# A change to a kernel

A Trainium2 kernel in raw Bass. Each change is traced through the code before it is run; then its result is given, and at the end why.

## The inputs

From the reference program:

~~~python
kernel_name = 'mk_flamingo_gated_d2_seqx_r4_da77c8'
~~~

The reference program's inputs, by name, type and shape:

~~~text
x: float32 [4, 512, 512]
fside_BxS2xS2_0: float32 [4, 512, 512]
ctx_1024: float32 [4, 512, 256]
fside_BxSx2_0: float32 [4, 512, 2]
g_xattn: float32 [2]
g_ffn: float32 [2]
L0_ffn_gate_w: float32 [8, 512]
L0_ffn_gate_b: float32 [8]
L0_ffn_W1: float32 [8, 256, 512]
L0_ffn_W2: float32 [8, 512, 256]
L0_ffn_W3: float32 [8, 256, 512]
L0_ffn_Ws1: float32 [256, 512]
L0_ffn_Ws2: float32 [512, 256]
L0_ffn_Ws3: float32 [256, 512]
L1_xattn_Wq: float32 [512, 512]
L1_xattn_Wkv: float32 [256, 1024]
L1_xattn_Wout: float32 [512, 512]
L1_xattn_bout: float32 [512]
L1_ffn_router_w: float32 [8, 512]
L1_ffn_w1: float32 [8, 512, 128]
L1_ffn_w2: float32 [8, 128, 512]
L1_ffn_w3: float32 [8, 512, 128]
~~~

## The kernel

This version passes the check below. Parts that the changes do not touch are left out, as marked.

~~~python
import math
from contextlib import ExitStack, contextmanager
import numpy as np
import concourse.bass as bass
from concourse import mybir
P = 128
F32 = mybir.dt.float32
BF16 = mybir.dt.bfloat16
F16 = mybir.dt.float16
I32 = mybir.dt.int32
U32 = mybir.dt.uint32
ALU = mybir.AluOpType
# ... lines 13 to 19 left out
HEAD = 16
PAIR_SWAP = [i ^ 1 for i in range(32)]
class Chain:
    def __init__(self, eng, sem, base=0):
        self.eng, self.sem, self.base, self.n = eng, sem, base, 0
    def step(self, ins):
        ins.then_inc(self.sem, 1)
        self.n += 1
    def wait(self):
        self.eng.wait_ge(self.sem, self.base + self.n)
@contextmanager
def signals(nc, prefix):
    held = []
    def sem(name):
        held.append(nc.alloc_semaphore(f"{prefix}{name}"))
        return held[-1]
    yield sem
    with nc.Block() as block:
        @block.gpsimd
        def _(pool):
            pool.dma_reset()
            numbers = sorted(one.num for one in held)
            starts = [n for n in numbers if n - 1 not in numbers]
            for first in starts:
                last = first
                while last + 1 in numbers:
                    last += 1
                pool.sem_clear(range(first, last + 1))
    for one in held:
        nc.release_semaphore(one)
def flamingo_gated_stack(nc, x, fside_sq, ctx, fside_pos, g_xattn, g_ffn, gate_w, gate_b, W1, W2, W3,
                         Ws1, Ws2, Ws3, Wq, Wkv, Wout, bout, router_w, w1, w2, w3, out, upto=9):
    NB, S, D = x.shape
    TB = S // P
    NT = NB * TB
    DC = D // P
    I0 = ctx.shape[2]
    with ExitStack() as top:
        X = top.enter_context(nc.sbuf_tensor("X", [P, NT, D], F32))
        identf = top.enter_context(nc.sbuf_tensor("identf", [P, P], F32))
        identb = top.enter_context(nc.sbuf_tensor("identb", [P, P], BF16))
        tg = top.enter_context(nc.sbuf_tensor("tg", [P, 4], F32))
        ln_eps = top.enter_context(nc.sbuf_tensor("ln_eps", [P, 1], F32))
        PS = top.enter_context(nc.psum_tensor("PS", [P, 8, 512], F32))
        tables = nc.dram_tensor("rope_tables", (NB, P, 2, S), F32).ap()
        k_raw = nc.dram_tensor("k_raw", (NB * DC, P, S), F32).ap()
        k_parts = nc.dram_tensor("k_parts", (NB, 3, D, S), BF16).ap()
        v_dram = nc.dram_tensor("v_units", (NB, DC, P, TB, (P // HEAD) * 2 * HEAD), F32).ap()
        l0_xattn(nc, X, PS, identf, identb, tg, ln_eps, x, fside_sq, ctx, g_xattn, g_ffn, fside_pos, Wkv, tables, k_raw, v_dram)
# ... lines 69 to 77 stand in the diff
             tables_dram, k_raw, v_dram):
    NB, S, D = x.shape
    TB, DC = S // P, D // P
    I0 = ctx.shape[2]
    IC = I0 // P
    with ExitStack() as s:
        def sb(name, shape, dt=F32):
            return s.enter_context(nc.sbuf_tensor(name, shape, dt))
        sem = s.enter_context(signals(nc, "l0_"))
        class Linear:
            def __init__(self, n, k, xin, win, banks):
# ... lines 89 to 139 left out
        side = SideJobs(nc, sb, sem, PS, identf, ctx, fside_pos, Wkv, tables_dram, k_raw, v_dram)
# ... lines 141 to 149 left out
        steps = sem("vector_steps")
# ... lines 151 to 160 left out
        block = s.enter_context(nc.Block())
        @block.sync
        def _(sp):
            sp.dma_start(X[:, 0:TB, :], x_v[:, 0:TB, :]).then_inc(x_loaded[0], 16)
            sp.dma_start(guw[:], fside_v[0]).then_inc(up.w_loaded, 16)
            sp.dma_start(dw[:], ctx_v[0]).then_inc(down.w_loaded, 16)
            sp.dma_start(gates[:, 0:2], g_xattn.partition_broadcast(P)).then_inc(gates_loaded, 16)
            sp.dma_start(gates[:, 2:4], g_ffn.partition_broadcast(P)).then_inc(gates_loaded, 16)
            side.sync_start(sp)
            sp.dma_start(X[:, TB:, :], x_v[:, TB:, :]).then_inc(x_loaded[1], 16)
            with sp.Fori(1, NB) as b:
                sp.wait_ge(up.scales_ready, b)
                sp.dma_start(guw[:], fside_v[bass.ds(b, 1)].rearrange("a p t d -> p (a t) d")).then_inc(up.w_loaded, 16)
                side.sync_load(sp, b)
                sp.wait_ge(down.scales_ready, b)
                sp.dma_start(dw[:], ctx_v[bass.ds(b, 1)].rearrange("a p t d -> p (a t) d")).then_inc(down.w_loaded, 16)
                side.sync_store(sp, b - 1)
            side.sync_store(sp, NB - 1)
            side.sync_end(sp)
        @block.gpsimd
        def _(pool):
            pool.memset(identf[:], 0.0).then_inc(consts_ready, 1)
            pool.memset(identb[:], 0.0).then_inc(consts_ready, 1)
            pool.memset(ln_eps[:], LN_EPS).then_inc(consts_ready, 1)
            pool.wait_ge(consts_ready, 3)
            for m in (identf, identb):
                pool.affine_select(out=m[:], in_=m[:], compare_op=ALU.not_equal, fill=1.0, base=0,
                                   pattern=[[-1, P]], channel_multiplier=1).then_inc(consts_ready, 1)
            side.pool(pool)
# ... lines 190 to 235 left out
        def _(pe):
            pe.wait_ge(consts_ready, 5)
            side.tensor_start(pe)
            def batch(b, first, last):
                pe_linear(pe, b, up, (0, 1, 2, 3), first)
                pe_linear(pe, b, down, (4, 5, 6, 7), first)
                side.tensor_end(pe, b)
            batches(pe, batch)
# ... lines 244 to 260 left out
        def _(act):
            act.wait_ge(gates_loaded, 32)
            nc.scalar.activation(tg[:], gates[:], ACT.Tanh).then_inc(tg_ready, 1)
            act.wait_ge(consts_ready, 5)
            side.scalar_start(act)
            def root(b):
                act.wait_ge(var_ready, b + 1)
                nc.scalar.activation(sd[:], mv[:, :, 1], ACT.Sqrt, bias=ln_eps[:]).then_inc(sd_ready, 1)
            def batch(b, first, last):
                act_linear(act, b, up, (0, 1, 2), first)
                side.scalar(act, b, 3, first)
                for t in range(TB):
                    act.wait_ge(hs_ready, b * TB + t + 1)
                    nc.scalar.activation(silu_g[:, t, :], hs[:, t, 0:I0], ACT.Silu).then_inc(silu_ready, 1)
                act_linear(act, b, down, (4, 5, 6), first)
                if not last:
                    root(b + 1)
                side.scalar(act, b, 7, first)
            root(0)
            batches(act, batch)
        def vector_scales(v, b, L, ch, meanwhile=(None, None)):
# ... lines 282 to 287 left out
            ch.wait()
            ch.step(nc.vector.tensor_scalar(L.amax[:], L.amax[:], QUANT_EPS, None, ALU.max))
            ch.wait()
            ch.step(nc.vector.reciprocal(L.inv_w[:], L.amax[:, L.kc:]))
            ch.wait()
            nc.vector.tensor_tensor(L.ratio[:], L.amax[:, 0:L.kc], L.inv_w[:], ALU.mult).then_inc(L.ratio_ready, 1)
            v.wait_ge(L.root_ready, b + 1)
            ch.step(nc.vector.tensor_scalar(L.s_col[:], L.root[:], QUANT_EPS, None, ALU.max))
            ch.wait()
# ... lines 297 to 300 left out
            ch.wait()
            ch.step(nc.vector.tensor_reduce(L.row_max[:, 0:4], L.xs[:], AX.X, ALU.max, apply_absolute_value=True))
            ch.step(nc.vector.tensor_reduce(L.row_max[:, 4:8], L.ws[:], AX.X, ALU.max, apply_absolute_value=True))
            ch.wait()
            ch.step(nc.vector.tensor_scalar(L.scale[:], L.row_max[:], QUANT_EPS, 1.0 / QMAX, ALU.max, ALU.mult))
            ch.wait()
# ... lines 307 to 310 left out
            ch.wait()
# ... lines 312 to 323 left out
        def _(v):
            v.wait_ge(x_loaded[0], 16)
            STATS, SCALES, Y = TB + 1, 14, TB - 1
            def rows(b, t):
                return X[:, bass.ds(b * TB + t, 1), :].rearrange("p a d -> p (a d)")
            def norm_steps(b):
# ... lines 330 to 333 left out
                def normalize():
                    ch.wait()
# ... lines 336 to 341 left out
                    ch.wait()
# ... lines 343 to 347 left out
            def batch(b, first, last):
# ... lines 349 to 352 left out
                for t in range(TB):
                    v.wait_ge(up.product_done, b * TB + t + 1)
                    nc.vector.scalar_tensor_tensor(hs[:, t, :], PS[:, t, :], up.scale[:, t:t + 1], up.wsc_row[:],
                                                   ALU.mult, ALU.mult).then_inc(hs_ready, 1)
# ... lines 357 to 370 left out
                nc.vector.scalar_tensor_tensor(xb.rearrange("p t d -> p (t d)"), y[:].rearrange("p t d -> p (t d)"),
                                               tg[:, 0:1], xb.rearrange("p t d -> p (t d)"), ALU.mult, ALU.add).then_inc(x_updated, 1)
# ... lines 373 to 379 left out
class Moe:
    def __init__(self, name, tokens, experts, inner, dt):
        self.name, self.E, self.I, self.dt = name, experts, inner, dt
        self.IC = inner // P
        self.NT = tokens // P
        self.tiles = -(-(2 * self.NT + experts - 1) // (2 * UNROLL)) * 2 * UNROLL
UNROLL = 4
class Weights:
    FILLS, RING = 6, 4
    def __init__(self, nc, sb, sem, PS, identf, W13, W2, W1_d, W2_d, W3_d, Ws1, Ws2, Ws3):
        self.nc, self.PS, self.identf, self.W13, self.W2 = nc, PS, identf, W13, W2
        self.E, self.I, self.D = W1_d.shape
        self.IC, self.DC = self.I // P, self.D // P
        assert self.DC + self.IC == self.FILLS and 2 * self.I == 512
        self.raw13 = sb("raw13", [P, 2 * self.IC, self.D])
        self.raw2 = sb("raw2", [P, self.DC, self.I])
        self.loaded13, self.loaded2 = sem("loaded13"), sem("loaded2")
        self.filled, self.taken = sem("filled"), sem("fill_taken")
        rows = "(t p) d -> p t d"
        self.sources = [(Ws1.rearrange(rows, p=P), Ws3.rearrange(rows, p=P), Ws2.rearrange(rows, p=P))]
        self.sources += [(W1_d[e].rearrange(rows, p=P), W3_d[e].rearrange(rows, p=P), W2_d[e].rearrange(rows, p=P))
                         for e in range(self.E)]
# ... lines 402 to 420 left out
        for m, block in enumerate(blocks):
# ... lines 422 to 425 left out
        which = (n - 1) % (self.E + 1)
# ... lines 427 to 429 left out
def moe_front(nc, X, PS, identf, ln_eps, moe, router_w, before, ones_b, gate_b, softmax_first, weights, pos,
              tile_set, token_of, xn_dram, shared=None, load_weights=None):
    NB, TB = moe.NT // 4, 4
    D = X.shape[2]
    DC, E, I, IC = D // P, moe.E, moe.I, moe.IC
    with ExitStack() as s:
        def sb(name, shape, dt=F32):
            return s.enter_context(nc.sbuf_tensor(f"{moe.name}r_{name}", shape, dt))
        sem = s.enter_context(signals(nc, f"{moe.name}_"))
# ... lines 439 to 450 left out
        gate_b_row = sb("gate_b", [P, E])
# ... lines 452 to 466 left out
        steps = sem("norm_steps")
        xn_v = xn_dram.rearrange("(b t p) d -> b p t d", p=P, t=TB)
        router = Router(nc, sb, sem, PS[:, 4, :], moe, before, ones_b, logits, gate_b_row, softmax_first, weights, pos,
                        tile_set, token_of, xh[:].rearrange("p t d -> p (t d)").bitcast(F16))
        if shared:
            W13, W2, tgate, raw = shared
            turned = Weights(nc, sb, sem, PS, identf, W13, W2, *raw)
# ... lines 474 to 506 left out
        block = s.enter_context(nc.Block())
        @block.sync
        def _(sp):
            sp.dma_start(rw[:], router_w).then_inc(rw_loaded, 16)
            if gate_b is not None:
                sp.dma_start(gate_b_row[:], gate_b.partition_broadcast(P)).then_inc(gb_loaded, 16)
                sp.wait_ge(gb_loaded, 16)
            if shared:
                turned.sync(sp)
            else:
                for b in range(NB):
                    store(sp, b)
                sp.wait_ge(xn_stored, 16 * NB)
        @block.vector
        def _(v):
            ch = Chain(v, steps)
            def norm(b):
                for t in range(TB):
                    ch.step(nc.vector.bn_stats(stats[:, t, :], X[:, b * TB + t, :]))
                ch.wait()
# ... lines 527 to 531 left out
                ch.wait()
# ... lines 533 to 566 left out
        def _(act):
# ... lines 568 to 572 left out
            def root(b):
                act.wait_ge(var_ready, b + 1)
                nc.scalar.activation(sd[:], mv[:, :, 1], ACT.Sqrt, bias=ln_eps[:]).then_inc(sd_ready, 1)
# ... lines 576 to 593 left out
            def take_z(j):
# ... lines 595 to 597 left out
                nc.scalar.activation(Z[j % TB][:], PS[:, 7, :], ACT.Copy, scale=tgate).then_inc(z_ready, 1)
            def tile(j):
# ... lines 600 to 603 left out
                nc.scalar.copy(UP[j % 2][:], PS[:, 5, I:2 * I]).then_inc(silu_ready, 1)
# ... lines 605 to 609 left out
                nc.scalar.copy(HT[j % 2][:].rearrange("p c n -> p (c n)"), PS[:, 6, 0:I]).then_inc(HT_ready, 1)
# ... lines 611 to 613 left out
        def _(pool):
            router.pool_start(pool)
            if shared:
                store(pool, 0)
            def gate(j):
                pool.wait_ge(silu_ready, j + 1)
                if j >= 2:
                    pool.wait_ge(h_turned, j - 1)
                nc.gpsimd.tensor_tensor(H[j % 2][:], SG[j % 2][:], UP[j % 2][:], ALU.mult).then_inc(gated, 1)
            if load_weights:
                load_weights(pool)
            if shared:
                for b in range(NB):
                    if b < LAST:
                        store(pool, b + 1)
                    for t in range(TB):
                        gate(b * TB + t)
                pool.wait_ge(xn_stored, 16 * NB)
        @block.tensor
        def _(pe):
# ... lines 634 to 688 left out
class Router:
    def __init__(self, nc, sb, sem, bank, moe, before, ones_b, logits, gate_b_row, softmax_first, weights, pos,
                 tile_set, token_of, onehot):
        self.nc, self.bank, self.moe, self.before, self.ones_b, self.logits = nc, bank, moe, before, ones_b, logits
        self.gate_b_row, self.softmax_first, self.weights, self.pos = gate_b_row, softmax_first, weights, pos
        self.tile_set, self.token_of = tile_set, token_of
        E, NT, R = moe.E, moe.NT, moe.tiles
        by_tile = self.by_tile = [P, NT, E]
        self.top = sb("top", [P, 2, NT])
# ... lines 698 to 734 left out
        self.steps = sem("route_steps")
# ... lines 736 to 740 left out
    def pool_start(self, pool):
        moe = self.moe
# ... lines 743 to 745 left out
        pool.iota(self.tile_iota[:], pattern=[[1, moe.tiles]], base=0, channel_multiplier=0, **exact).then_inc(self.iotas_ready, 1)
# ... lines 747 to 757 left out
    def scalar_place(self, act):
        act.wait_ge(self.placed, 1)
        self.nc.scalar.copy(self.token_of[:], self.bank[:, 0:self.moe.tiles]).then_inc(self.token_of_ready, 1)
# ... lines 761 to 768 left out
    def tensor(self, pe):
# ... lines 770 to 773 left out
        self.nc.tensor.matmul(self.bank[:, n:2 * n], self.ones_b[:], m, start=True, stop=True).then_inc(self.ranks_done, 1)
    def vector(self, v):
        nc, E, NT, R = self.nc, self.moe.E, self.moe.NT, self.moe.tiles
        ch = Chain(v, self.steps)
        def do(ins):
            ch.step(ins)
            ch.wait()
# ... lines 781 to 788 left out
        if self.softmax_first:
            do(nc.vector.tensor_reduce(self.top[:, 0, :], self.logits[:], AX.X, ALU.max))
            nc.vector.tensor_tensor(self.rank[:], self.logits[:], over_e(self.top[:, 0, :]), ALU.subtract).then_inc(self.shifted, 1)
# ... lines 792 to 810 left out
        else:
            v.wait_ge(self.mask_ready, 1)
            nc.vector.tensor_tensor(self.first[:], self.top[:, 1, :], self.top[:, 0, :], ALU.subtract).then_inc(self.shifted, 1)
# ... lines 814 to 842 left out
        ch.wait()
# ... lines 844 to 848 left out
        ch.wait()
        nc.vector.tensor_copy(self.pos[:], self.posf[:]).then_inc(self.slots_ready, 1)
# ... lines 851 to 856 left out
class KeyRotation:
    LAG = 1
    STEPS = 7
    def __init__(self, nc, sb, sem, k_raw, tables_dram, k_parts):
        self.nc, self.k_raw, self.tables_dram, self.k_parts = nc, k_raw, tables_dram, k_parts
        self.NB, _, _, self.S = tables_dram.shape
        self.units = k_raw.shape[0]
        self.DC = self.units // self.NB
        self.tab = sb("rotation", [P, self.NB, 2, self.S])
        self.raw = [sb(f"k_raw{k}", [P, 1, self.S]) for k in range(2)]
        self.swapped = sb("k_swapped", [P, 1, self.S])
        self.parts = [sb(f"k_parts{k}", [P, 3, self.S], BF16) for k in range(2)]
        self.tab_loaded = sem("rotation_loaded")
        self.raw_loaded = [sem(f"k_raw_loaded{k}") for k in range(2)]
        self.cut = sem("k_cut")
        self.parts_stored = [sem(f"k_parts_stored{k}") for k in range(2)]
        self.steps = sem("k_steps")
    def at(self, group, turn, lag):
        half = turn // 2 - lag
        batch, chunk = group + half // self.DC, half % self.DC
        number = batch * self.DC + chunk
        if isinstance(number, int) and not 0 <= number < self.units:
            return None
        return number, batch, chunk
    def sync_start(self, sp):
        sp.dma_start(self.tab[:], self.tables_dram.rearrange("b p k s -> p b k s")).then_inc(self.tab_loaded, 16)
    def sync(self, sp, group, turn):
# ... lines 884 to 886 left out
        if unit:
# ... lines 888 to 890 left out
            sp.dma_start(self.raw[k][:, 0, :], self.k_raw[bass.ds(m, 1)].rearrange("a p s -> p (a s)")).then_inc(self.raw_loaded[k], 16)
# ... lines 892 to 900 left out
    def vector(self, v, group, turn):
# ... lines 902 to 907 left out
        ch = Chain(v, self.steps, m * self.STEPS)
        if turn % 2 == 0:
# ... lines 910 to 914 left out
            ch.wait()
            ch.step(nv.tensor_tensor(raw, raw, self.tab[:, bass.ds(b, 1), 0, :], ALU.mult))
            ch.step(nv.tensor_tensor(swapped, swapped, self.tab[:, bass.ds(b, 1), 1, :], ALU.mult))
            ch.wait()
            ch.step(nv.tensor_tensor(raw, raw, swapped, ALU.add))
        else:
            ch.n = 4
            ch.wait()
# ... lines 923 to 925 left out
            ch.wait()
            ch.step(nv.tensor_tensor(raw, raw, parts[:, 0:1, :], ALU.subtract))
            ch.wait()
            ch.step(nv.tensor_copy(parts[:, 1:2, :], raw))
            ch.wait()
            nv.tensor_tensor(parts[:, 2:3, :], raw, parts[:, 1:2, :], ALU.subtract).then_inc(self.cut, 1)
def expert_tiles(nc, PS, ident, moe, W13, W2, tile_set, token_of, xn_dram, y_dram, keys=None):
    I, IC, T, dt = moe.I, moe.IC, moe.tiles, moe.dt
    D = xn_dram.shape[1]
# ... lines 935 to 938 left out
    with ExitStack() as s:
        def sb(name, shape, dt=F32):
            return s.enter_context(nc.sbuf_tensor(f"{moe.name}_{name}", shape, dt))
        sem = s.enter_context(signals(nc, f"{moe.name}_"))
# ... lines 943 to 966 left out
        block = s.enter_context(nc.Block())
# ... lines 968 to 996 left out
        def _(pool):
            def gather(j, k):
                if not (isinstance(j, int) and j < U):
                    pool.wait_ge(x_turned, j - U + 1)
                    pool.wait_ge(gathered[k], nth(j, k, 16) - 16)
                pool.tensor_copy(idx[:, k:k + 1], token_of[:, bass.ds(j, 1)]).then_inc(idx_ready, 1)
                pool.wait_ge(idx_ready, j + 1)
                pool.nop(nofuse=True)
                pool.indirect_dma_start(out=G[k][:], out_offset=None, in_=xn_dram,
                                        in_offset=bass.IndirectOffsetOnAxis(ap=idx[:, k:k + 1].bitcast(U32), axis=0)).then_inc(gathered[k], 16)
            pipelined(pool, [(gather, 0)])
        @block.tensor
        def _(pe):
# ... lines 1010 to 1054 left out
        def _(act):
            def copy_x(j, k):
                act.wait_ge(x_turned, j + 1)
                if not (isinstance(j, int) and j < U):
                    act.wait_ge(up_done, j - U + 1)
                src = PS[:, k % 2, 0:D // 2].bitcast(dt) if narrow else PS[:, k % 2, :]
                nc.scalar.copy(GT[k][:].rearrange("p c n -> p (c n)"), src).then_inc(GT_ready, 1)
            def silu(j, k):
                if narrow:
                    act.wait_ge(h13_ready, j + 1)
                    src = H13[k][:, 0:I]
                else:
                    act.wait_ge(up_done, j + 1)
                    src = PS[:, 2 + k % 2, 0:I]
                if not (isinstance(j, int) and j < U):
                    act.wait_ge(h_ready, j - U + 1)
                nc.scalar.activation(SG[k][:], src, ACT.Silu).then_inc(silu_ready, 1)
            def copy_y(j, k):
                act.wait_ge(y_done, j + 1)
                if not (isinstance(j, int) and j < U):
                    act.wait_ge(y_stored[k], nth(j, k, 16) - 16)
                nc.scalar.copy(Y[k][:], PS[:, 6 + k % 2, :]).then_inc(y_ready, 1)
            pipelined(act, [(copy_x, 0), (silu, 1), (copy_y, th + 1)])
        @block.vector
        def _(v):
            def round_h(j, k):
                v.wait_ge(up_done, j + 1)
                if not (isinstance(j, int) and j < U):
                    v.wait_ge(h_ready, j - U + 1)
                nc.vector.tensor_copy(H13[k][:], PS[:, 2 + k % 2, 0:2 * I]).then_inc(h13_ready, 1)
            def gate(j, k):
                v.wait_ge(silu_ready, j + 1)
                if not (isinstance(j, int) and j < U):
                    v.wait_ge(h_turned, j - U + 1)
                if narrow:
                    v.wait_ge(h13_ready, j + 1)
                up_half = H13[k][:, I:] if narrow else PS[:, 2 + k % 2, I:2 * I]
                nc.vector.tensor_tensor(H[k][:], SG[k][:], up_half, ALU.mult).then_inc(h_ready, 1)
            def copy_h(j, k):
                v.wait_ge(h_turned, j + 1)
                if not (isinstance(j, int) and j < U):
                    v.wait_ge(y_done, j - U + 2)
                src = PS[:, 4 + k % 2, 0:I // 2].bitcast(dt) if narrow else PS[:, 4 + k % 2, 0:I]
                nc.vector.tensor_copy(HT[k][:].rearrange("p c n -> p (c n)"), src).then_inc(HT_ready, 1)
            pipelined(v, ([(round_h, 1)] if narrow else []) + [(gate, 1), (copy_h, th)],
                      (lambda group, i: key_work.vector(v, group, i)) if keys else None)
        @block.sync
        def _(sp):
            def store(j, k):
                sp.wait_ge(y_ready, j + 1)
                sp.dma_start(y_v[bass.ds(j, 1)].rearrange("a p d -> p (a d)"), Y[k][:]).then_inc(y_stored[k], 16)
            if keys:
                key_work.sync_start(sp)
            pipelined(sp, [(store, th + 1)], (lambda group, i: key_work.sync(sp, group, i)) if keys else None)
            if keys:
# ... lines 1110 to 1162 stand in the diff
        @block.gpsimd
        def _(pool):
            pool.memset(before[:], 1.0).then_inc(ready, 1)
            pool.memset(ones_b[:], 1.0).then_inc(ready, 1)
            pool.wait_ge(ready, 2)
# ... lines 1168 to 1193 stand in the diff
                [("v", 0), ("v", 1)], [], [("v", 2)], [("v", 3)])
    JOBS = [job for slot in SCHEDULE for job in slot]
    WAVES = 17
    def __init__(self, nc, sb, sem, PS, identf, ctx, fside_pos, Wkv, tables_dram, k_raw, v_dram):
        self.nc, self.bank, self.identf = nc, PS[:, self.BANK, :], identf
        self.fside_pos, self.Wkv, self.tables_dram, self.k_raw, self.v_dram = fside_pos, Wkv, tables_dram, k_raw, v_dram
        self.NB, self.S, C = ctx.shape
        self.NPOS = fside_pos.shape[2]
        self.CC, self.TB, self.D = C // P, self.S // P, Wkv.shape[1] // 2
        self.DC, self.NH = self.D // P, self.D // HEAD
        S = self.S
# ... lines 1205 to 1208 left out
        self.pos = sb("pos", [1, S, self.NPOS])
# ... lines 1210 to 1238 left out
    def sync_start(self, sp):
        sp.dma_start(self.wkv[:], self.Wkv.rearrange("(c p) n -> p c n", p=P)).then_inc(self.wkv_loaded, 16)
        sp.dma_start(self.cin[:], self.ctx_v[0]).then_inc(self.ctx_loaded, 16)
        sp.dma_start(self.pos[:], self.fside_pos[0:1]).then_inc(self.ctx_loaded, 16)
    def sync_load(self, sp, b):
        sp.wait_ge(self.made, self.count(b - 1, "r", 0))
        sp.dma_start(self.cin[:], self.ctx_v[bass.ds(b, 1)].rearrange("a p t c -> p (a t) c")).then_inc(self.ctx_loaded, 16)
        sp.dma_start(self.pos[:], self.fside_pos[bass.ds(b, 1)]).then_inc(self.ctx_loaded, 16)
    def sync_store(self, sp, b):
        for c in range(self.DC):
            sp.wait_ge(self.taken, self.count(b, "k", c))
            sp.dma_start(self.k_raw[bass.ds(b * self.DC + c, 1)].rearrange("a p s -> p (a s)"), self.kf[:, c, :]).then_inc(self.k_stored, 16)
# ... lines 1251 to 1315 left out
    def pool(self, pool):
# ... lines 1317 to 1332 left out
        def batch(b, first):
            ch = Chain(pool, self.steps_wave, b * self.WAVES)
            def do(ins):
                ch.step(ins)
                ch.wait()
# ... lines 1338 to 1342 left out
            for k, quarter in ((0, 0.25), (1, 0.0)):
                rest = self.rest[:, k, :]
                do(g.tensor_scalar(self.turns[:], self.ang[:], 1 / (2 * math.pi), quarter, ALU.mult, ALU.add))
                do(g.tensor_scalar(self.turns[:], self.turns[:], ROUNDER, ROUNDER, ALU.add, ALU.subtract))
                src = self.ang[:]
                for c in (TWO_PI_HI, TWO_PI_MID, TWO_PI_LO):
                    do(g.tensor_scalar(self.whole[:], self.turns[:], -c, 0.0, ALU.mult, ALU.add))
# ... lines 1350 to 1358 left out
            g.tensor_scalar(self.tab[:, 1, :], self.tab[:, 1, :], self.cols[:, 1:2], None, ALU.mult).then_inc(self.tab_ready, 1)
            pool.wait_ge(self.tab_ready, b + 1)
            pool.nop(nofuse=True)
            pool.dma_start(self.tables_dram[bass.ds(b, 1)].rearrange("a p k s -> p (a k) s"), self.tab[:]).then_inc(self.tab_stored, 16)
# ... lines 1363 to 1366 left out
def rotate_and_cut(eng, ch, src, swapped, turned, tab, n, parts, ready):
    cos = tab[:, 0, :].unsqueeze(1).to_broadcast([P, n, 512])
    sin = tab[:, 1, :].unsqueeze(1).to_broadcast([P, n, 512])
    ch.step(eng.tensor_tensor(turned, src, cos, ALU.mult))
    ch.step(eng.tensor_tensor(swapped, swapped, sin, ALU.mult))
    ch.wait()
    ch.step(eng.tensor_tensor(turned, turned, swapped, ALU.add))
    ch.wait()
    ch.step(eng.tensor_scalar(parts[0], turned, 1.0, 0.0, ALU.mult, ALU.add))
    ch.wait()
    ch.step(eng.tensor_tensor(turned, turned, parts[0], ALU.subtract))
    ch.wait()
# ... lines 1379 to 1385 stand in the diff
    Q_PART = (0, 0, 1, 1, 0, 2)
    K_PART = (0, 1, 0, 1, 2, 0)
    SLOTS = len(Q_PART)
    KR = SLOTS * HEAD
    RING = 4
    NU = NB * DC
    assert DC == RING
    q_parts = nc.dram_tensor("a_q_parts", (NU, 3, P, S), BF16).ap()
    m_rows = nc.dram_tensor("a_m_rows", (NU, 3 * HU, S), BF16).ap()
    with ExitStack() as s:
        def sb(name, shape, dt=F32):
            return s.enter_context(nc.sbuf_tensor(f"a_{name}", shape, dt))
        sem = s.enter_context(signals(nc, "a_"))
# ... lines 1399 to 1405 left out
        E = [sb(f"E{k}", [P, 4, S]) for k in range(2)]
# ... lines 1407 to 1414 left out
        parts = sb("parts", [P, 3, S], BF16)
        top = sb("top", [P, HU, TB])
        ntop = sb("ntop", [P, TB, HU])
        mcut = sb("mcut", [P, TB, 3, HU], BF16)
        mT = sb("mT", [3 * HU, S], BF16)
        OT = sb("OT", [P, S])
# ... lines 1421 to 1426 stand in the diff
        tab_loaded = sem("tab_loaded")
        kv_loaded = [sem(f"kv_loaded{k}") for k in range(RING)]
        q_stored = sem("q_stored")
        m_stored = sem("m_stored")
        m_loaded = sem("m_loaded")
        job_done = sem("job_done")
# ... lines 1433 to 1456 left out
        def is_unit(b, c):
            return not isinstance(b, int) or 0 <= 4 * b + c < NU
        def is_batch(b):
            return not isinstance(b, int) or 0 <= b < NB
        def before(b, c, n):
# ... lines 1462 to 1467 left out
        def jobs(b, c, slot):
# ... lines 1469 to 1478 left out
            add(4, "o", before(b, c, 1), 1)
            add(8, "a", before(b, c, 1))
            add(10, "m", before(b, c, -1))
# ... lines 1482 to 1506 left out
        def max_heads(b, c):
            return [(before(b, c, -1), 4 + st) if st < 4 else (before(b, c, -2), st - 4) for st in range(8)]
        def n_max(unit, h, pair):
            b, c = unit
            return b * (DC * HU * 2) + c * HU * 2 + h * 2 + pair + 1
        def n_st(unit, step, h):
# ... lines 1513 to 1518 stand in the diff
        def _(sp):
            sp.dma_start(wq[:], Wq.rearrange("(c p) n -> p c n", p=P)).then_inc(w_loaded, 16)
            sp.dma_start(wo[:], Wout.rearrange("(c p) n -> p c n", p=P)).then_inc(w_loaded, 16)
            sp.dma_start(tbias[:], bout.partition_broadcast(P)).then_inc(w_loaded, 16)
            def turn(b, c):
                unit = before(b, c, -3)
# ... lines 1525 to 1527 left out
                if unit[1] == 0:
                    if not is_first(unit):
                        sp.wait_ge(parts_ready, n_unit(unit) - 1)
                    sp.dma_start(tab[0][:], tables_dram[bass.ds(unit[0], 1)].rearrange("a p k s -> p (a k) s")).then_inc(tab_loaded, 16)
                if not is_first(unit, RING):
                    sp.wait_ge(pv_done, n_unit(unit, 8) - RING * 8)
                for i, part in enumerate(K_PART):
                    sp.dma_start(K6[k][i * HEAD:(i + 1) * HEAD], k_parts[bass.ds(unit[0], 1), part, k * P:(k + 1) * P, :]
                                 .rearrange("a (h d) s -> d (a h) s", d=HEAD)).then_inc(kv_loaded[k], 16)
                sp.dma_start(V[k][:].rearrange("p t h d -> p (t h d)"), v_dram[bass.ds(unit[0], 1), k].rearrange("a p t n -> p (a t n)")).then_inc(kv_loaded[k], 16)
                sp.wait_ge(parts_ready, n_unit(unit))
                u_q = q_parts[bass.ds(unit[0] * DC + k, 1)]
                sp.dma_start(u_q.rearrange("a i p s -> p (a i) s"), parts[:]).then_inc(q_stored, 16)
                sp.wait_ge(q_stored, n_unit(unit, 16))
                for i, part in enumerate(Q_PART):
                    sp.dma_start(Q6[k][i * HEAD:(i + 1) * HEAD], q_parts[bass.ds(unit[0] * DC + k, 1), part]
                                 .rearrange("a (h d) s -> d (a h) s", d=HEAD)).then_inc(q_loaded[k], 16)
            turns(sp, turn)
        @block.gpsimd
# ... lines 1547 to 1554 stand in the diff
                    pool.wait_ge(tab_loaded, (q[0] + 1) * 16)
                    if not is_first(q):
                        pool.wait_ge(q_stored, n_unit(q, 16) - 16)
                    rotate_and_cut(nc.gpsimd, Chain(pool, steps_rotate, (n_unit(q) - 1) * ROTATE), qf[:], swapped[:], qf[:],
                                   tab[0], 1, [parts[:, i:i + 1, :] for i in range(3)], parts_ready)
                unit = before(b, c, -1)
# ... lines 1561 to 1563 left out
                row = m_rows[bass.ds(unit[0] * DC + unit[1], 1)]
# ... lines 1565 to 1572 left out
        @block.tensor
        def _(pe):
# ... lines 1575 to 1577 left out
            def do(kind, unit, extra):
                b, c = unit
                if kind == "x":
                    pe.wait_ge(xh_ready, b + 1)
                    for t in range(TB):
                        last = nc.tensor.transpose(B[:, t * P:(t + 1) * P], xh[:, t, extra * P:(extra + 1) * P], identf[:])
# ... lines 1584 to 1675 left out
        def _(act):
            act.wait_ge(w_loaded, 48)
            def turn(b, c):
# ... lines 1679 to 1715 left out
                for step in range(8):
                    if c == 0 and step == 3 and is_batch(b + 1):
                        act.wait_ge(var_ready, b + 2)
                        nc.scalar.activation(sd[:], mv[:, :, 1], ACT.Sqrt, bias=ln_eps[:]).then_inc(sd_ready, 1)
# ... lines 1720 to 1722 left out
                    if step == 0:
                        take_sum(before(b, c, 1), 1)
                    if step == 4:
                        take_sum((b, c), 0)
                    slot(2 * step + 1)
            turns(act, turn)
        @block.vector
        def _(v):
# ... lines 1731 to 1741 stand in the diff
                    for t in range(TB):
                        def stat(t=t):
                            if t == 0 and not (isinstance(nb, int) and nb == 0):
                                v.wait_ge(sd_ready, nb)
                            chn.step(nc.vector.bn_stats(stats[:, t, :], X[:, bass.ds(nb * TB + t, 1), :].rearrange("p a d -> p (a d)")))
                        at(t, stat)
                    def aggregate():
                        chn.wait()
                        v.nop(nofuse=True)
                        for t in range(TB):
                            last = nc.vector.bn_aggr(mv[:, t, :], stats[:, t, :])
                        last.then_inc(var_ready, 1)
                    def normalize():
                        v.wait_ge(sd_ready, nb + 1)
                        chn.step(nc.vector.reciprocal(rstd[:], sd[:]))
                        chn.wait()
                        if not (isinstance(nb, int) and nb == 0):
                            v.wait_ge(xT_ready, nb * DC)
                        for t in range(TB):
                            last = nc.vector.tensor_scalar(xh[:, t, :], X[:, bass.ds(nb * TB + t, 1), :].rearrange("p a d -> p (a d)"),
                                                           mv[:, t, 0:1], rstd[:, t:t + 1], ALU.subtract, ALU.mult)
                        last.then_inc(xh_ready, 1)
                    def add_bias():
                        v.wait_ge(xh_ready, nb + 1)
                        nc.vector.tensor_tensor(X[:, bass.ds(nb * TB, TB), :], X[:, bass.ds(nb * TB, TB), :],
                                                tbias[:].unsqueeze(1).to_broadcast([P, TB, D]), ALU.add).then_inc(bias_added, 1)
                        v.wait_ge(bias_added, nb + 1)
                    at(4, aggregate)
                    at(8, normalize)
                    at(12, add_bias)
                q = before(b, c, -3)
                if is_unit(*q):
# ... lines 1774 to 1777 left out
                    at(2, swap)
                m = before(b, c, -1)
                if is_unit(*m):
                    chm = Chain(v, steps_max, (n_unit(m) - 1) * MAXCUT)
                    def cut_max():
# ... lines 1783 to 1786 left out
                        chm.wait()
                        chm.step(nc.vector.tensor_copy(mcut[:, :, 0, :], ntop[:]))
                        chm.wait()
                        chm.step(nc.vector.tensor_tensor(ntop[:], ntop[:], mcut[:, :, 0, :], ALU.subtract))
                        chm.wait()
                        chm.step(nc.vector.tensor_copy(mcut[:, :, 1, :], ntop[:]))
                        chm.wait()
# ... lines 1794 to 1796 left out
                def outs(n):
                    for kind, unit, extra in jobs(b, c, n):
                        if kind == "o":
# ... lines 1800 to 1803 left out
                            cho.wait()
# ... lines 1805 to 1807 left out
                            nc.vector.tensor_tensor(attn[:, :, lo:lo + 4 * HEAD].rearrange("p t (h d) -> p t h d", d=HEAD),
                                                    o[:, :, :, 0:HEAD], rsum[:].to_broadcast([P, TB, 4, HEAD]), ALU.mult).then_inc(o_normed, 1)
                            v.wait_ge(o_normed, n_unit(unit, 2) - 1 + extra)
                        if kind == "p":
                            v.wait_ge(projected, unit[0] * TB + extra + 1)
                            xt = X[:, bass.ds(unit[0] * TB + extra, 1), :].rearrange("p a d -> p (a d)")
                            nc.vector.scalar_tensor_tensor(xt, PS[:, 7, :], tgate, xt, ALU.mult, ALU.add).then_inc(x_added, 1)
                heads = max_heads(b, c)
                for n in range(16):
                    unit, h = heads[n // 2]
                    pair = n % 2
                    if is_unit(*unit):
                        v.wait_ge(scored, n_max(unit, h, pair))
                        nc.vector.tensor_reduce(top[:, h, 2 * pair:2 * pair + 2], PS[:, 2 * pair:2 * pair + 2, :], AX.X, ALU.max).then_inc(maxed, 1)
# ... lines 1822 to 1826 left out
def l1_ffn(nc, X, PS, identf, identb, tg, ln_eps, before, ones_b, router_w, w1, w2, w3, out):
    E, D, I = w1.shape
    NT, DC = X.shape[1], D // P
    moe = Moe("f1", NT * P, E, I, BF16)
    with ExitStack() as s:
        def sb(name, shape, dt=F32):
            return s.enter_context(nc.sbuf_tensor(f"f1_{name}", shape, dt))
        W13 = sb("W13", [P, E, DC, 2 * I], BF16)
        W2T = sb("W2", [P, E, 1, D], BF16)
        weights = sb("weights", [P, 2, NT])
        pos = sb("pos", [P, 2, NT], I32)
        tile_set = sb("tile_set", [P, moe.tiles], I32)
        token_of = sb("token_of", [P, moe.tiles], I32)
        xn = nc.dram_tensor("f1_xn", (NT * P, D), BF16).ap()
        ys = nc.dram_tensor("f1_y", (moe.tiles * P, D), BF16).ap()
        with signals(nc, "f1w_") as sem:
            w_loaded = sem("w_loaded")
            def load_weights(pool):
                for e in range(E):
                    for m, w in enumerate((w1, w3)):
                        pool.dma_start(W13[:, e, :, m * I:(m + 1) * I], w[e].rearrange("(c p) i -> p c i", p=P)).then_inc(w_loaded, 16)
                pool.dma_start(W2T[:, :, 0, :], w2.rearrange("e i d -> i e d")).then_inc(w_loaded, 16)
                pool.wait_ge(w_loaded, 16 * (2 * E + 1))
# ... lines 1850 to 1856 stand in the diff
def kernel(**inputs):
    import numpy as _np
    import concourse.bacc as _bacc
    from concourse import mybir as _mybir
    from concourse.bass_utils import run_bass_kernel_spmd as _run
    nc = _bacc.Bacc("TRN2", target_bir_lowering=False, num_devices=1)
    arrays, args = {}, []
    for name in _INS:
        a = _np.ascontiguousarray(inputs[name])
        arrays[f"in_{name}_dram"] = a
        args.append(nc.dram_tensor(f"in_{name}_dram", a.shape, _mybir.dt.from_np(a.dtype), kind="ExternalInput").ap())
    x = inputs['x']
    args.append(nc.dram_tensor("out_dram", x.shape, _mybir.dt.from_np(_np.dtype('float32')), kind="ExternalOutput").ap())
# ... lines 1870 to 1872 left out
~~~

## The check

Each version is built for the chip and then run in the instruction-level simulator with its race detector on. The run must end, and the outputs must be finite and agree with the reference within bounds. A version can fail by a data race, a semaphore race, a deadlock, NaN or inf, wrong values, a read of memory that it has not written, or a refusal by the build. The simulator fills memory that was never written with NaN and refuses most reads of bytes that still belong to an earlier tile. The race detector takes semaphore waits and drains, with what follows from them, as order. Queue order serves between TensorE's matmuls and transposes, except in the row-tile case below; on another engine it does not order a compute instruction's write after an earlier compute instruction's read, whatever the distance. It also counts as data races, when nothing orders them, two engines on one PSUM bank and 32-partition quadrant, reads included; two matmuls from different row tiles of one tiling mode into one bank and quadrant; and two Pool instructions in which different Q7 cores both read or both write the same 16 partitions, the cores being counted from each operand's start partition. A wait on an engine's compute instruction covers its earlier compute instructions. Most reads of SBUF or PSUM bytes last written under another tensor's name are refused, padding included.

## Change 1, to the kernel above

~~~diff
--- before.py
+++ after.py
@@ -69,9 +69,14 @@
         before = top.enter_context(nc.sbuf_tensor("before", [P, P], BF16))
         ones_b = top.enter_context(nc.sbuf_tensor("ones_b", [P, P], BF16))
         counting_constants(nc, before, ones_b)
-        l0_ffn(nc, X, PS, identf, tg, ln_eps, before, ones_b, gate_w, gate_b, W1, W2, W3, Ws1, Ws2, Ws3, k_raw, tables, k_parts)
+        weights = top.enter_context(nc.sbuf_tensor("l0_weights", [P, 2, NT], F32))
+        pos = top.enter_context(nc.sbuf_tensor("l0_pos", [P, 2, NT], I32))
+        ys = nc.dram_tensor("f0_y", (l0_moe(NT, W1.shape[0], W1.shape[1]).tiles * P, D), F32).ap()
+        l0_ffn(nc, X, PS, identf, tg, ln_eps, before, ones_b, gate_w, gate_b, W1, W2, W3, Ws1, Ws2, Ws3, k_raw, tables, k_parts,
+               weights, pos, ys)
         if upto >= 2:
-            attention(nc, X, PS, identf, identb, tg, ln_eps, tg[:, 1:2], Wq, Wout, bout, tables, k_parts, v_dram)
+            attention(nc, X, PS, identf, identb, tg, ln_eps, tg[:, 1:2], Wq, Wout, bout, tables, k_parts, v_dram,
+                      (weights, pos, ys, tg[:, 2:3]))
         if upto >= 3:
             l1_ffn(nc, X, PS, identf, identb, tg, ln_eps, before, ones_b, router_w, w1, w2, w3, out)
 def l0_xattn(nc, X, PS, identf, identb, tg, ln_eps, x, fside_sq, ctx, g_xattn, g_ffn, fside_pos, Wkv,
@@ -1110,53 +1115,59 @@
                 key_work.sync_end(sp)
             for k in range(U):
                 sp.wait_ge(y_stored[k], 16 * (T // U))
-def combine(nc, X, moe, weights, pos, tgate, y_dram, out=None):
-    D = X.shape[2]
+class Combine:
+    def __init__(self, nc, sb, sem, X, dt, weights, pos, tgate, y_dram, ring):
+        self.nc, self.X, self.weights, self.pos, self.tgate, self.y_dram, self.ring = nc, X, weights, pos, tgate, y_dram, ring
+        self.NT, D = X.shape[1], X.shape[2]
+        self.rows = [[sb(f"rows{k}_{r}", [P, D], dt) for k in range(2)] for r in range(ring)]
+        self.tw = sb("tw", [P, 2, self.NT])
+        self.tw_ready = sem("tw_ready")
+        self.fetched = [sem(f"fetched{r}") for r in range(ring)]
+        self.tile_added = sem("tile_added")
+        self.steps = sem("combine_steps")
+    def pool(self, pool, t):
+        r = t % self.ring
+        if t >= self.ring:
+            pool.wait_ge(self.tile_added, t - self.ring + 1)
+        for k in range(2):
+            pool.indirect_dma_start(out=self.rows[r][k][:], out_offset=None, in_=self.y_dram,
+                                    in_offset=bass.IndirectOffsetOnAxis(ap=self.pos[:, k, t:t + 1].bitcast(U32), axis=0),
+                                    ).then_inc(self.fetched[r], 16)
+    def vector_start(self, v):
+        self.nc.vector.tensor_scalar(self.tw[:], self.weights[:], self.tgate, None, ALU.mult).then_inc(self.tw_ready, 1)
+        v.wait_ge(self.tw_ready, 1)
+    def vector(self, v, t):
+        r, x = t % self.ring, self.X[:, t, :]
+        ch = Chain(v, self.steps, t)
+        v.wait_ge(self.fetched[r], 32 * (t // self.ring + 1))
+        ch.step(self.nc.vector.scalar_tensor_tensor(x, self.rows[r][0][:], self.tw[:, 0, t:t + 1], x, ALU.mult, ALU.add))
+        ch.wait()
+        self.nc.vector.scalar_tensor_tensor(x, self.rows[r][1][:], self.tw[:, 1, t:t + 1], x, ALU.mult, ALU.add).then_inc(self.tile_added, 1)
+def combine_and_store(nc, X, moe, weights, pos, tgate, y_dram, out):
     NT = moe.NT
     with ExitStack() as s:
         def sb(name, shape, dt=F32):
-            return s.enter_context(nc.sbuf_tensor(f"{moe.name}_{name}", shape, dt))
-        sem = s.enter_context(signals(nc, f"{moe.name}_"))
-        R = 4
-        rows = [[sb(f"rows{k}_{r}", [P, D], moe.dt) for k in range(2)] for r in range(R)]
-        tw = sb("tw", [P, 2, NT])
-        tw_ready = sem("tw_ready")
-        fetched = [sem(f"fetched{r}") for r in range(R)]
-        tile_added = sem("tile_added")
-        steps = sem("combine_steps")
-        if out is not None:
-            out_stored = sem("out_stored")
-            out_v = out.rearrange("b (t p) d -> p (b t) d", p=P)
+            return s.enter_context(nc.sbuf_tensor(f"{moe.name}c_{name}", shape, dt))
+        sem = s.enter_context(signals(nc, f"{moe.name}c_"))
+        rows = Combine(nc, sb, sem, X, moe.dt, weights, pos, tgate, y_dram, 4)
+        out_stored = sem("out_stored")
+        out_v = out.rearrange("b (t p) d -> p (b t) d", p=P)
         block = s.enter_context(nc.Block())
-        if out is not None:
-            @block.sync
-            def _(sp):
-                for t in range(1, NT, 2):
-                    sp.wait_ge(tile_added, t + 1)
-                    sp.dma_start(out_v[:, t - 1:t + 1, :], X[:, t - 1:t + 1, :]).then_inc(out_stored, 16)
-                sp.wait_ge(out_stored, 16 * (NT // 2))
+        @block.sync
+        def _(sp):
+            for t in range(1, NT, 2):
+                sp.wait_ge(rows.tile_added, t + 1)
+                sp.dma_start(out_v[:, t - 1:t + 1, :], X[:, t - 1:t + 1, :]).then_inc(out_stored, 16)
+            sp.wait_ge(out_stored, 16 * (NT // 2))
         @block.gpsimd
         def _(pool):
             for t in range(NT):
-                r = t % R
-                if t >= R:
-                    pool.wait_ge(tile_added, t - R + 1)
-                for k in range(2):
-                    pool.indirect_dma_start(out=rows[r][k][:], out_offset=None, in_=y_dram,
-                                            in_offset=bass.IndirectOffsetOnAxis(ap=pos[:, k, t:t + 1].bitcast(U32), axis=0),
-                                            ).then_inc(fetched[r], 16)
+                rows.pool(pool, t)
         @block.vector
         def _(v):
-            nc.vector.tensor_scalar(tw[:], weights[:], tgate, None, ALU.mult).then_inc(tw_ready, 1)
-            v.wait_ge(tw_ready, 1)
-            ch = Chain(v, steps)
+            rows.vector_start(v)
             for t in range(NT):
-                r = t % R
-                v.wait_ge(fetched[r], 32 * (t // R + 1))
-                ch.step(nc.vector.scalar_tensor_tensor(X[:, t, :], rows[r][0][:], tw[:, 0, t:t + 1], X[:, t, :], ALU.mult, ALU.add))
-                ch.wait()
-                nc.vector.scalar_tensor_tensor(X[:, t, :], rows[r][1][:], tw[:, 1, t:t + 1], X[:, t, :], ALU.mult, ALU.add).then_inc(tile_added, 1)
-            v.wait_ge(tile_added, NT)
+                rows.vector(v, t)
 def counting_constants(nc, before, ones_b):
     with signals(nc, "counting_") as sem, nc.Block() as block:
         ready = sem("ready")
@@ -1168,26 +1179,24 @@
             pool.affine_select(out=before[:], in_=before[:], compare_op=ALU.is_gt, fill=0.0, base=0,
                                pattern=[[1, P]], channel_multiplier=-1).then_inc(ready, 1)
             pool.wait_ge(ready, 3)
+def l0_moe(tiles, experts, inner):
+    return Moe("f0", tiles * P, experts, inner, F32)
 def l0_ffn(nc, X, PS, identf, tg, ln_eps, before, ones_b, gate_w, gate_b, W1, W2, W3, Ws1, Ws2, Ws3,
-           k_raw, tables_dram, k_parts):
+           k_raw, tables_dram, k_parts, weights, pos, ys):
     E, I, D = W1.shape
     NT = X.shape[1]
-    moe = Moe("f0", NT * P, E, I, F32)
+    moe = l0_moe(NT, E, I)
     with ExitStack() as s:
         def sb(name, shape, dt=F32):
             return s.enter_context(nc.sbuf_tensor(f"f0_{name}", shape, dt))
         W13 = sb("W13", [P, E + 1, D // P, 2 * I])
         W2T = sb("W2", [P, E + 1, moe.IC, D])
-        weights = sb("weights", [P, 2, NT])
-        pos = sb("pos", [P, 2, NT], I32)
         tile_set = sb("tile_set", [P, moe.tiles], I32)
         token_of = sb("token_of", [P, moe.tiles], I32)
         xn = nc.dram_tensor("f0_xn", (NT * P, D), F32).ap()
-        ys = nc.dram_tensor("f0_y", (moe.tiles * P, D), F32).ap()
         moe_front(nc, X, PS, identf, ln_eps, moe, gate_w, before, ones_b, gate_b, True, weights, pos, tile_set, token_of, xn,
                   shared=(W13, W2T, tg[:, 2:3], (W1, W2, W3, Ws1, Ws2, Ws3)))
         expert_tiles(nc, PS, identf, moe, W13, W2T, tile_set, token_of, xn, ys, (k_raw, tables_dram, k_parts))
-        combine(nc, X, moe, weights, pos, tg[:, 2:3], ys)
 class SideJobs:
     BANK = 5
     SCHEDULE = ([("x", 0), ("x", 1), ("r", 0), ("k", 0)], [], [("k", 1)], [("k", 2), ("k", 3)],
@@ -1379,7 +1388,7 @@
     ch.step(eng.tensor_scalar(parts[1], turned, 1.0, 0.0, ALU.mult, ALU.add))
     ch.wait()
     eng.tensor_tensor(parts[2], turned, parts[1], ALU.subtract).then_inc(ready, 1)
-def attention(nc, X, PS, identf, identb, tg, ln_eps, tgate, Wq, Wout, bout, tables_dram, k_parts, v_dram):
+def attention(nc, X, PS, identf, identb, tg, ln_eps, tgate, Wq, Wout, bout, tables_dram, k_parts, v_dram, routed):
     NT, D = X.shape[1], X.shape[2]
     NB, TB, DC, S = NT // 4, 4, D // P, 512
     HU = P // HEAD
@@ -1421,6 +1430,8 @@
         rsum = sb("rsum", [P, TB, 4, 1])
         attn = sb("attn", [P, TB, D])
         attnT = sb("attnT", [P, DC, S])
+        weights, pos, ys, ffn_gate = routed
+        rows = Combine(nc, sb, sem, X, F32, weights, pos, ffn_gate, ys, 2)
         w_loaded = sem("w_loaded")
         tbias_ready = sem("tbias_ready")
         ones_ready = sem("ones_ready")
@@ -1513,6 +1524,12 @@
             b, c = unit
             return b * (DC * 32) + c * 32 + step * 4 + h + 1
         block = s.enter_context(nc.Block())
+        def tiles_to_add(b, c):
+            if isinstance(b, int) and b == -1:
+                return [TB + 2 * c, TB + 2 * c + 1]
+            if isinstance(b, int) and b == 0:
+                return [3 * TB + c]
+            return []
         def is_first(unit, n=1):
             return isinstance(unit[0], int) and 4 * unit[0] + unit[1] - n < 0
         @block.sync
@@ -1547,8 +1564,12 @@
         def _(pool):
             for k in range(RING):
                 pool.memset(K6[k][KR:KR + 3], 1.0).then_inc(ones_ready, 1)
+            for t in range(TB):
+                rows.pool(pool, t)
             ROTATE = 6
             def turn(b, c):
+                for t in tiles_to_add(b, c):
+                    rows.pool(pool, t)
                 q = before(b, c, -3)
                 if is_unit(*q):
                     pool.wait_ge(swapped_ready, n_unit(q))
@@ -1731,11 +1752,16 @@
             v.wait_ge(w_loaded, 48)
             nc.vector.tensor_scalar(tbias[:], tbias[:], tgate, None, ALU.mult).then_inc(tbias_ready, 1)
             v.wait_ge(tbias_ready, 1)
+            rows.vector_start(v)
+            for t in range(TB):
+                rows.vector(v, t)
             NORM, MAXCUT = TB + 1, 4
             def turn(b, c):
                 tasks = {n: [] for n in range(16)}
                 def at(n, fn):
                     tasks[n].append(fn)
+                for i, t in enumerate(tiles_to_add(b, c)):
+                    at(10 + 4 * i, lambda t=t: rows.vector(v, t))
                 if c == 0 and is_batch(b + 1):
                     nb = b + 1
                     chn = Chain(v, steps_norm, nb * NORM)
@@ -1850,7 +1876,7 @@
             moe_front(nc, X, PS, identf, ln_eps, moe, router_w, before, ones_b, None, False, weights, pos, tile_set, token_of, xn,
                       load_weights=load_weights)
         expert_tiles(nc, PS, identb, moe, W13, W2T, tile_set, token_of, xn, ys)
-        combine(nc, X, moe, weights, pos, tg[:, 3:4], ys, out)
+        combine_and_store(nc, X, moe, weights, pos, tg[:, 3:4], ys, out)
 _INS = ['x', 'fside_BxS2xS2_0', 'ctx_1024', 'fside_BxSx2_0', 'g_xattn', 'g_ffn', 'L0_ffn_gate_w', 'L0_ffn_gate_b',
         'L0_ffn_W1', 'L0_ffn_W2', 'L0_ffn_W3', 'L0_ffn_Ws1', 'L0_ffn_Ws2', 'L0_ffn_Ws3', 'L1_xattn_Wq', 'L1_xattn_Wkv',
         'L1_xattn_Wout', 'L1_xattn_bout', 'L1_ffn_router_w', 'L1_ffn_w1', 'L1_ffn_w2', 'L1_ffn_w3']
~~~

### Trace

1. The diff, in order.
- Top level: `weights`, `pos` become `l0_weights`, `l0_pos` with top-level lifetime; `ys` is made there; all three go to `l0_ffn` and, with `tg[:, 2:3]`, to `attention`.
- `combine` becomes class `Combine` (`rows`, `tw`, `tw_ready`, `fetched`, `tile_added`, `steps`) plus `combine_and_store`. The closing `v.wait_ge(tile_added, NT)` is gone.
- `l0_ffn`: loses its own tensors and its `combine` call; `l0_moe` gives the shape.
- `attention`: new `Combine` with ring 2, and `tiles_to_add`.
- Pool: gathers for tiles 0..3 before the turns, then `tiles_to_add` at each turn's head.
- Vector: `vector_start`, tiles 0..3 before the turns, then tasks at slots 10 and 14.
- The last call becomes `combine_and_store`.

2. Are the moved tensors written under their new names before they are read? `moe_front` receives `weights` and `pos` as parameters, and its router writes `self.pos` (and the weights) through those handles. `expert_tiles` writes `ys`, and `sp.wait_ge(y_stored[k], 16 * (T // U))` drains the stores before its block ends. `ys` has `l0_moe(...).tiles * P` rows, the same formula as before. Closed.

3. Is every tile added exactly once? `assert DC == RING` gives DC = 4, so D = 512. The schedule covers 0..3 up front; b = -1 gives c=0: 4,5; c=1: 6,7; c=2: 8,9; c=3: 10,11; b = 0 gives 12, 13, 14, 15. That is 16 tiles, which fits NB = 4. The body of `turns` is left out. The code `is_batch(b + 1)` with `nb == 0` requires an integer turn b = -1. Integer guards such as `is_unit(*before(b, c, 1))`, which must reject unit -1 at (0, 0), point to an integer b = 0.

4. Are tiles added before their batch is normalized? Batch nb is read at turn (nb-1, 0). Batch 1 at (0,0) needs 4..7, which are added in (-1,0) and (-1,1). Batch 2 at (1,0) needs 8..11, added in (-1,2) and (-1,3). Batch 3 at (2,0) needs 12..15, added in (0,0) to (0,3). Batch 0 at (-1,0) needs 0..3, issued just before the turns. Issue order is right; completion is taken up in step 7.

5. Ring and semaphores. Tile t uses r = t % 2. Tiles 0 and 1 gather freely; tile 2 waits `tile_added` >= 1, tile 3 waits >= 2. Vector waits `fetched[r]` for 32, 32, 64, 64; for tile 15, 32 * 8 = 256. Two DMAs share a `fetched[r]`, but both are needed and the next pair comes only after `tile_added` covers both reads of that slot. `Chain(v, self.steps, t)` waits for t + 1, and exactly one step is issued per tile, so the counts fit. The `tile_added` wait also orders the overwriting gather after the reads.

6. Can Pool and Vector block each other? Before the turns, Vector needs `w_loaded` 48 from SP and then only gathers 0..3. Pool at (-1,0) waits 3 and 4, which the prologue supplies. At (-1,1), tiles 6 and 7 wait 5 and 6, supplied by slots 10 and 14 of (-1,0); those need `fetched` of tiles 4 and 5, already gathered. Slot 8 there needs `sd_ready` 1, which ACT gives at step 3 after `var_ready` 1 from slot 4. At (0,0), tile 12 waits 11, met by tile 10 in (-1,3) slot 10. At (0,3), tile 15 waits 14, met by tile 13 in (0,1). No cycle appears in the printed lines.

7. What waits lie between the second add of tile 3 and its first reader on Vector? The last prologue instruction is `scalar_tensor_tensor(x, self.rows[r][1][:], ...).then_inc(self.tile_added, 1)` on X[:, 3, :]. It is preceded by `ch.wait()` at 4, which covers tile 3's first add and everything earlier, so tiles 0, 1 and 2 are complete. Nothing on Vector waits for `tile_added` 4.
Next comes turn (-1, 0). Its `tiles_to_add` tasks sit at slots 10 and 14. The stat tasks sit at slots 0..3. For t = 0 the guard `not (isinstance(nb, int) and nb == 0)` is false, so no `sd_ready` wait is made. The four `chn.step(nc.vector.bn_stats(...))` then issue, the fourth reading X[:, 3, :]; the first `chn.wait()` is at slot 4, after them.

8. Does some other job in slots 0..3 insert a wait? `before(b, c, -3)` is unit -1, so no swap. `before(b, c, -1)` is -3 and `before(b, c, -2)` is -2, so no `scored` wait. Jobs "o" and "p" concern earlier units, which do not exist either. The dispatch at 1822 to 1826 is left out, but no printed line supplies a wait. The Trainium skill's VectorE page says the per-op DRAIN does not make a same-engine read after write safe, and that back-to-back operations can read a tail stale. It also measures that an intervening DVE op removes the staleness. Three `bn_stats` operations intervene here, so values would probably be right. The detector, however, takes waits and drains as order, and neither stands between these two accesses. The removed `v.wait_ge(tile_added, NT)` was what supplied it.

9. Do later tiles share the gap? Tile 5 is added at slot 14 of (-1,0), and its reader is in (0,0). Tile 6's `ch.wait()` in (-1,1) covers it. Tile 11 is covered by tile 12's wait, and tile 15 by many waits before (2,0). Tile 4 at slot 10 touches different X bytes from `add_bias` at slot 12. Only tile 3 is exposed.

10. Remaining operands. `tw` is waited for by `tw_ready`. `rows` are F32 like `ys`, and `tg[:, 2:3]` is a [P,1] F32 scalar. Attention's SBUF grows by 4 * 2048 + 128 bytes = 8320 per partition; the total cannot be formed with the allocations left out. In `combine_and_store`, SP waits `tile_added` up to NT and the stores, so the lost Vector wait is harmless there.

11. Weighing: schedule, ring and ownership hold up. The fault met first would be Vector's `bn_stats` of X tile 3 in turn (-1,0), unordered with the preceding second add on every schedule. The forecast is a data race; the doubt lies in the distance of three operations and the lines left out.

Verdict before the run: it fails with a data race (chance of passing: 22 in 100).

### Result

The version failed with a data race.

~~~text
RaceCondition: Single-core race (core 0)
READ(X) without proper synchronization with prior op WRITE(X) which is DVE instruction #600, but this READ is only synchronized with DVE instructions through #599.
Prior Instruction I-10771 : DVE TensorScalarPtr wait:S[a_combine_steps]>=4 out=[dt.float32@X_set+1536:[[8192, 128], [1, 512]]] in=[dt.float32@a_rows1_1_set:[[512, 128], [1, 512]], dt.float32@a_tw_set+19:[[32, 128], [1, 1]], dt.float32@X_set+1536:[[8192, 128], [1, 512]]] op0=AluOpType.mult reverse0=False op1=AluOpType.add reverse1=False apply_transpose=False is_tensor_scalar_addr=False is_scalar_tensor_tensor=True is_tensor_tensor_scan=False negate_second_output=False  update:S[a_tile_added]++1
Current Instruction I-10775 : DVE BNStats out=[dt.float32@a_stats_set+18:[[24, 128], [1, 6]]] in=[dt.float32@X_set+1536:[[8192, 128], [1, 512]]]  update:S[a_steps_norm]++1
~~~

## Trying a fix

Step 7 found this: DVE #600 is tile 3's second add, `X_set+1536`, waiting `a_combine_steps` >= 4, and the reader is the fourth `bn_stats`, synchronized only through #599. A repair must wait for the fourth `tile_added` once, after the prologue; the turns' adds have later waits.

~~~diff
--- before.py
+++ after.py
@@ -1756,4 +1756,5 @@
             for t in range(TB):
                 rows.vector(v, t)
+            v.wait_ge(rows.tile_added, TB)
             NORM, MAXCUT = TB + 1, 4
             def turn(b, c):
~~~

The four prologue adds raise `tile_added` to exactly TB, so the new wait is always met and orders every batch 0 `bn_stats` after them. It adds no memory and no increment, and the gathers it rests on need only counts 1 and 2. Later tiles meet at least one covering wait before their readers. What remains is a second fault in the left-out dispatch or turn loop that this early race hid; that risk is modest. Chance of passing: 86 in 100.

The patched version passed the check.

The run confirms that the one wait closes the race and that no second fault shows in the simulator; the patched version was not run on a chip. The patch cures the fault with real order and keeps the whole change. It gives up only the chance that the `bn_stats` of tiles 0..2 start before tile 3's second add has completed. The try's sentence that a repair must wait for the fourth `tile_added` after the prologue is stricter than the rule: a drain there, or the same wait just before the fourth `bn_stats`, would order the pair too.

## Why change 1 failed

The deciding rule comes from the check: a Vector read after a Vector write is ordered only by waits and drains with what follows from them, not by queue order. Before the change, the last add was covered by, among others, the closing `v.wait_ge(tile_added, NT)` of `combine`, and `v.wait_ge(tbias_ready, 1)` in `attention`, which waits for a Vector instruction that then came after all the adds. The change drops the first wait and puts the adds behind the second.

The Trainium skill's VectorE page measured that one intervening DVE op removes such staleness. Three stand between here, so likely only the checker objects (not run).

The trace in hindsight. The forecast was right, and steps 7 and 8, which decide it, hold but for step 8's last sentence: the message names the pair of step 7, but the removed wait was not alone in supplying the order, since `v.wait_ge(tbias_ready, 1)` covered the adds too while they came before it. Recounted, tile 15's `fetched` value 256 and the 8320 bytes for the tensors of `Combine` hold. As the growth of SBUF during attention, step 10's figure is short: `l0_weights` and `l0_pos`, now held at the top level, add 2 × 128 bytes, which makes 8576 per partition. Step 8 rested on the left-out slot dispatch, and step 3 inferred the body of `turns`. The message settles the first doubt: no wait there covered the write. Since the patched version adds only one wait and passes, it also settles the space, ring and deadlock doubts of steps 5, 6 and 10 for the simulator.

To carry over. When work moves into another block, its closing wait may go and waits that followed it may now come before it. Take the last accesses of each moved loop and find the wait or drain that covers them before the next conflicting access, on the same queue or another; between compute instructions, queue order serves only between TensorE's matmuls and transposes, and not between matmuls from different row tiles of one tiling mode into one bank and quadrant. Check the first trip, where guards skip waits.
